# A change to a kernel

A Trainium2 kernel in raw Bass. Each change is traced through the code before it is run; then its result is given, and at the end why.

## The inputs

From the reference program:

~~~python
kernel_name = 'mk_adj_preln_d2_adj_r2_13adc2'
~~~

The reference program's inputs, by name, type and shape:

~~~text
x: float32 [2048, 512]
adj: float32 [2048, 2048]
L0_gnn_W_seq: float32 [512, 512]
L0_gnn_a1: float32 [32]
L0_gnn_a2: float32 [32]
L0_gnn_W_out: float32 [512, 512]
L0_gnn_b_out: float32 [512]
L1_gnn_adj_scaling_factor: float32 []
L1_gnn_weight: float32 [512, 512]
L1_gnn_wgt_alpha: float32 []
L1_gnn_act_alpha: float32 []
L1_gnn_act_alpha2: float32 []
~~~

## The kernel

This version passes the check below. Parts that the changes do not touch are left out, as marked.

~~~python
from contextlib import ExitStack
import concourse.bass as bass
from concourse import mybir
F32 = mybir.dt.float32
F16 = mybir.dt.float16
BF16 = mybir.dt.bfloat16
FP8 = mybir.dt.float8e4
U8 = mybir.dt.uint8
U32 = mybir.dt.uint32
ALU = mybir.AluOpType
ACT = mybir.ActivationFunctionType
AXX = mybir.AxisListType.X
RMAX = bass.bass_isa.ReduceOp.max
RADD = bass.bass_isa.ReduceOp.add
P = 128
SLOPE = 0.2
EPS = 1e-5
ACT_LEVELS = 15.0
WGT_LEVELS = 7.0
MAGIC = 1.5 * 2.0 ** 23
SHARP = 2.0 ** 100
VTOP = 2.0 ** 15
ONE8 = 0x38
MONE8 = 0xB8
def gat_block_kernel(nc, x, adj, w_seq, a1, a2, w_out, b_out, adj_sf, w_l1, wgt_alpha, act_alpha, act_alpha2, out):
    N, D = x.shape
    DH = a1.shape[0]
    H = D // DH
    NT = N // P
    KC = D // P
    HP = 2
    NPAIR = H // HP
    NHALF = 2
    HN = N // NHALF
    HT = HN // P
# ... lines 36 to 45 stand in the diff
        def sb(name, shape, dt):
            return ctx.enter_context(nc.sbuf_tensor(name, shape, dt))
        def sem(name):
            return ctx.enter_context(nc.semaphore(name))
        adjT = sb("adjT", [P, NT, N], U8)
        seqh = sb("seqh", [P, NT, H, DH], F32)
        region = sb("region", [P, 16384], F32)
        vparts = sb("vparts", [P, 2, NT, HP * HC], F16)
        s1row = sb("s1row", [P, NHALF, HP, HN], F32)
        wout = sb("wout", [P, KC, D], F32)
        wq = sb("wq", [P, KC, D], BF16)
        vtmp = sb("vtmp", [P, 2, NT, HP, C], F32)
# ... lines 58 to 64 stand in the diff
        s12 = sb("s12", [P, NT, 2 * H], F32)
        avals = sb("avals", [P, NT, H], F32)
        bvals = sb("bvals", [P, NT, H], F32)
        tvals = sb("tvals", [P, NT, H], F32)
        tmpn = sb("tmpn", [P, NT, H], F32)
        uvals = sb("uvals", [P, NT, H, 2], F32)
        negs2 = sb("negs2", [P, 2, HP, NT], F32)
        sharp2 = sb("sharp2", [P, 2, HP, NT], F32)
# ... lines 73 to 79 stand in the diff
        par = sb("par", [P, 32], F32)
        lnst = sb("lnst", [P, 2, 6], F32)
        lnmv = sb("lnmv", [P, 2, 2], F32)
        lnve = sb("lnve", [P, 2], F32)
        lnrs = sb("lnrs", [P, 2], F32)
        lnrq = sb("lnrq", [P, 2], F32)
        lnnm = sb("lnnm", [P, 2], F32)
        cut = [0]
        def carve(n):
            cut[0] += n
            return region[:, cut[0] - n:cut[0]]
        adjf = carve(2 * N).rearrange("p (b n) -> p b n", b=2)
        adjb = carve(N).bitcast(BF16).rearrange("p (b n) -> p b n", b=2)
        xs = carve(2 * D).rearrange("p (b n) -> p b n", b=2)
        hs = carve(2 * D).rearrange("p (b n) -> p b n", b=2)
        hT = carve(2 * D).rearrange("p (b c n) -> p b c n", b=2, c=KC)
# ... lines 96 to 109 stand in the diff
        x1 = carve(NT * D).rearrange("p (t n) -> p t n", t=NT)
        supq = carve(NT * D // 2).bitcast(BF16).rearrange("p (t n) -> p t n", t=NT)
        hidT = carve(2 * D).rearrange("p (b c n) -> p b c n", b=2, c=KC)
        zs = carve(2 * D).rearrange("p (b n) -> p b n", b=2)
        es = carve(2 * D).rearrange("p (b n) -> p b n", b=2)
        h2 = carve(2 * D).rearrange("p (b n) -> p b n", b=2)
# ... lines 116 to 118 left out
        us = vflat[:, 4 * D:8 * D].bitcast(F32).rearrange("p (b n) -> p b n", b=2)
        outs = s1row[:].rearrange("p a b c -> p (a b c)")[:, 0:4 * D].rearrange("p (b n) -> p b n", b=4)
        bank = [ctx.enter_context(nc.psum_tensor(f"bank{i}", [P, 512], F32)) for i in range(8)]
        (SF, WA_, AA, AA2, WSUM, WMEAN, WNMEAN, WSS, WVAR, WSCALE, QS, RSF, SUPC, OUTC, GV, ONE_, IV,
         NHALFC, EPSC, NMAGIC, WSTD, T0, T1, HALFN) = range(24)
# ... lines 124 to 135 stand in the diff
        x_in = [sem(f"x_in{b}") for b in range(2)]
        adj_in = [sem(f"adj_in{b}") for b in range(2)]
        s1row_in = [sem(f"s1row_in{f}") for f in range(NHALF)]
        out_done = [sem(f"out_done{b}") for b in range(4)]
        def settled(eng):
            eng.sem_inc(S["gate"])
        block = ctx.enter_context(nc.Block())
        A_STEPS = NT + 3
# ... lines 144 to 165 stand in the diff
            for g in range(4):
                sp.dma_start(s1_dram.rearrange("h (c g n) -> g h c n", g=4, n=P)[g],
                             s1T[32 * g:32 * g + H, :, :]).then_inc(S["s1_stored"], 16)
            sp.wait_ge(S["s1_stored"], 64)
            sp.wait_ge(S["wq_ready"], 1)
            def row_load(f, pair):
                src = s1_dram[bass.ds(pair * HP, HP), f * HN:(f + 1) * HN]
                sp.dma_start(s1row[:, f, :, :], src.partition_broadcast(P)).then_inc(s1row_in[f], 16)
            for f in range(NHALF):
                row_load(f, 0)
            with sp.Fori(1, NPAIR) as pair:
# ... lines 177 to 183 stand in the diff
            sp.wait_ge(S["x1_loaded"], 64)
            for t in range(NT):
                sp.wait_ge(S["fin_done"], t + 1)
                sp.dma_start(out[t * P:(t + 1) * P, :], outs[:, t % 4, :]).then_inc(out_done[t % 4], 16)
            for b in range(4):
                sp.wait_ge(out_done[b], 16 * NT // 4)
        @block.gpsimd
        def _(pool):
            pool.memset(identf[:], 0.0).then_inc(S["idf_zero"], 1)
            pool.memset(identb[:], 0.0).then_inc(S["idb_zero"], 1)
            pool.memset(pc(NHALFC), -0.5).then_inc(S["const_ready"], 1)
            pool.memset(pc(NMAGIC), -MAGIC).then_inc(S["const_ready"], 1)
            pool.wait_ge(S["idf_zero"], 1)
            pool.affine_select(out=identf[:], in_=identf[:], compare_op=ALU.not_equal, fill=1.0, base=0,
                               pattern=[[-1, P]], channel_multiplier=1).then_inc(S["const_ready"], 1)
# ... lines 199 to 206 stand in the diff
                pool.tensor_scalar(lnve[:, b:b + 1], lnmv[:, b, 1:2], EPS, None, ALU.add).then_inc(S[ve], 1)
                pool.wait_ge(S[ve], t + 1)
                pool.tensor_tensor(lnrs[:, b:b + 1], lnve[:, b:b + 1], pc(NHALFC), ALU.pow).then_inc(S[rs], 1)
                pool.wait_ge(S[rs], t + 1)
                r = lnrs
                if quant:
                    pool.tensor_tensor(lnrq[:, b:b + 1], lnrs[:, b:b + 1], pc(QS), ALU.mult).then_inc(S[rq], 1)
                    pool.wait_ge(S[rq], t + 1)
# ... lines 215 to 289 stand in the diff
                pool.wait_ge(S["comb_mul"], unit + 1)
# ... lines 291 to 310 stand in the diff
            for t in range(C_STEPS):
                u = t - 3
# ... lines 313 to 323 left out
                if 0 <= u < NT:
# ... lines 325 to 327 left out
                    pool.tensor_scalar(qb[:, u % 2, :], h2[:, u % 2, :], -MAGIC, None, ALU.add).then_inc(S["qb_ready"], 1)
        @block.scalar
        def _(act):
            for t in range(A_STEPS):
                b = t % 2
                u = t - 3
                if 0 <= u < NT:
# ... lines 335 to 344 stand in the diff
                    act.wait_ge(adj_in[b], 16 * (t // 2 + 1))
                    if t >= 2:
                        act.wait_ge(S["adjp_hi"], t - 1)
                    act.activation(adjb[:, b, :], adjf[:, b, :], ACT.Copy, accum_out=deg[:, t:t + 1]).then_inc(S["adj_cast"], 1)
                    act.wait_ge(S["nm_ready"], t + 1)
                    if t >= 2:
                        act.wait_ge(S["hTp_ready"], t - 1)
                    act.activation(hs[:, b, :], xs[:, b, :], ACT.Relu, bias=lnnm[:, b:b + 1],
                                   scale=lnrs[:, b:b + 1]).then_inc(S["h_ready"], 1)
                u = t - 1
                if 0 <= u < NT:
                    act.wait_ge(S["adjp_lo"], u + 1)
                    act.activation(adjT[:, 0:8, u * P:(u + 1) * P],
                                   bank[5][:].bitcast(BF16).rearrange("p (t n) -> p t n", t=8),
                                   ACT.Copy, scale=float(MONE8)).then_inc(S["adjT_lo"], 1)
            act.wait_ge(S["s1Tp_ready"], 1)
            act.activation(s1T[:], bank[7][:].rearrange("p (c n) -> p c n", c=KC), ACT.Copy).then_inc(S["s1T_copied"], 1)
            act.wait_ge(S["prep_dve"], 1)
# ... lines 363 to 384 stand in the diff
                    act.wait_ge(S["min_ready"], u + 1)
                    act.activation(es[:, u % 2, :], es[:, u % 2, :], ACT.Exp).then_inc(S["e_ready"], 1)
# ... lines 387 to 400 left out
                if 0 <= u < NT:
                    act.wait_ge(S["u_up"], u + 1)
                    act.activation(supq[:, u, :], us[:, u % 2, :], ACT.Identity, bias=pc(NMAGIC)).then_inc(S["sup_ready"], 1)
                u = t - 3
                if 0 <= u < NT:
                    act.wait_ge(S["cnm"], u + 1)
                    if u >= 2:
                        act.wait_ge(S["qb_ready"], u - 1)
                    act.activation(h2[:, u % 2, :], x1[:, u, :], ACT.Relu, bias=lnnm[:, u % 2:u % 2 + 1],
# ... lines 410 to 432 stand in the diff
                    dve.wait_ge(x_in[b], 16 * (t // 2 + 1))
                    dve.bn_stats(lnst[:, b, :], xs[:, b, :]).then_inc(S["bn_done"], 1)
                    dve.wait_ge(S["bn_done"], t + 1)
# ... lines 436 to 446 stand in the diff
                    dve.tensor_scalar(empty[:, t:t + 1], deg[:, t:t + 1], 0.5, None, ALU.is_lt).then_inc(S["empty_done"], 1)
                    dve.wait_ge(S["empty_done"], t + 1)
                    dve.tensor_scalar(adjb[:, b, :], adjb[:, b, :], empty[:, t:t + 1], None, ALU.add).then_inc(S["adj_fixed"], 1)
                u = t - 1
                if 0 <= u < NT:
                    dve.wait_ge(S["hTp_ready"], u + 1)
                    if u >= 2:
                        dve.wait_ge(S["seqp_ready"], u - 1)
                    dve.tensor_copy(hT[:, u % 2], bank[u % 2][:].rearrange("p (c n) -> p c n", c=KC)).then_inc(S["hT_ready"], 1)
                    dve.wait_ge(S["adjp_hi"], u + 1)
# ... lines 457 to 466 stand in the diff
            def link(ins):
                chain[0] += 1
                ins.then_inc(S["prep_pool"], 1)
                dve.wait_ge(S["prep_pool"], chain[0])
            link(dve.tensor_tensor(avals[:], s12[:, :, H:2 * H], s2max, ALU.subtract))
            link(dve.tensor_scalar(bvals[:], avals[:], SLOPE, None, ALU.mult))
# ... lines 473 to 529 stand in the diff
                if 0 <= u < NT:
                    dve.wait_ge(S["e_ready"], u + 1)
                    dve.wait_ge(S["r_ready"], u + 1)
                    dve.scalar_tensor_tensor(x1[:, u, :], es[:, u % 2, :], -1.0, x1[:, u, :], ALU.add, ALU.add).then_inc(S["x1_ready"], 1)
# ... lines 534 to 563 left out
            for t in range(NT):
# ... lines 565 to 567 left out
                dve.scalar_tensor_tensor(outs[:, t % 4, :], bank[t % 8][:], fscale[:, t:t + 1], x1[:, t, :],
                                         ALU.mult, ALU.add).then_inc(S["fin_done"], 1)
# ... lines 570 to 576 stand in the diff
                    pe.wait_ge(S["h_ready"], u + 1)
                    if u >= 2:
                        pe.wait_ge(S["hT_ready"], u - 1)
                    for c in range(KC):
                        ins = pe.transpose(bank[u % 2][:, c * P:(c + 1) * P], hs[:, u % 2, c * P:(c + 1) * P], identf[:])
                    ins.then_inc(S["hTp_ready"], 1)
                    pe.wait_ge(S["adj_fixed"], u + 1)
                    for half, (full, done) in enumerate((("adjp_lo", "adjT_lo"), ("adjp_hi", "adjT_hi"))):
# ... lines 585 to 587 left out
                        for j in range(8):
                            ins = pe.transpose(dst[:, j * P:(j + 1) * P],
                                               adjb[:, u % 2, (8 * half + j) * P:(8 * half + j + 1) * P], identb[:])
                        ins.then_inc(S[full], 1)
                u = t - 2
                if 0 <= u < NT:
                    pe.wait_ge(S["hT_ready"], u + 1)
                    if u >= 2:
# ... lines 596 to 601 stand in the diff
                    ins.then_inc(S["seqp_ready"], 1)
            pe.wait_ge(S["seqd_done"], NT)
            for c in range(KC):
                ins = pe.transpose(bank[7][:, c * P:(c + 1) * P],
                                   s12[:, 4 * c:4 * c + 4, :].rearrange("p t k -> p (t k)"), identf[:])
            ins.then_inc(S["s1Tp_ready"], 1)
# ... lines 608 to 643 stand in the diff
                    pe.wait_ge(S["qb_ready"], u + 1)
                    if u >= 2:
                        pe.wait_ge(S["qT_ready"], u - 1)
                    dst = bank[4 + u % 2][:, 0:D // 2].bitcast(BF16)
                    for c in range(KC):
                        ins = pe.transpose(dst[:, c * P:(c + 1) * P], qb[:, u % 2, c * P:(c + 1) * P], identb[:])
                    ins.then_inc(S["qTp_ready"], 1)
                u = t
                if u < NT:
                    if u >= 2:
                        pe.wait_ge(S["hidT_ready"], u - 1)
                    for c in range(KC):
                        ins = pe.transpose(bank[u % 2][:, c * P:(c + 1) * P],
# ... lines 657 to 659 left out
                if 0 <= u < NT:
# ... lines 661 to 663 left out
                    for c in range(KC):
                        ins = pe.matmul(bank[6 + u % 2][:], qT[:, u % 2, c, :], wq[:, c, :], start=c == 0, stop=c == KC - 1)
                    ins.then_inc(S["up_ready"], 1)
                u = t - 1
                if 0 <= u < NT:
# ... lines 669 to 671 left out
                    for c in range(KC):
                        ins = pe.matmul(bank[2 + u % 2][:], hidT[:, u % 2, c, :], wout[:, c, :], start=c == 0, stop=c == KC - 1)
                    ins.then_inc(S["zsum_ready"], 1)
            pe.wait_ge(S["sup_ready"], NT)
            for t in range(NT):
                if t >= 8:
                    pe.wait_ge(S["fin_done"], t - 7)
                for jt in range(NT):
                    ins = pe.matmul(bank[t % 8][:], adjT8[:, jt, t * P:(t + 1) * P], supq[:, jt, :],
# ... lines 681 to 701 left out
~~~

## The check

Each version is built for the chip and then run in the instruction-level simulator with its race detector on. The run must end, and the outputs must be finite and agree with the reference within bounds. A version can fail by a data race, a semaphore race, a deadlock, NaN or inf, wrong values, a read of memory that it has not written, or a refusal by the build. The simulator fills memory that was never written with NaN and refuses most reads of bytes that still belong to an earlier tile.

## Change 1, to the kernel above

~~~diff
--- before.py
+++ after.py
@@ -36,10 +36,12 @@
     C = DH + 1
     HC = 2 * 2 * C
     JG = 4
-    NG = HP * NT // JG
+    UG = NT // JG
+    NG = HP * UG
+    RING = NHALF * UG
     BODY = 2 * NHALF
     NU = NPAIR * NHALF
-    ACT_OF = [3, 2, 3, 2, 3, 2, 3, 2]
+    ACT_OF = [3, 2, 2, 3, 2, 2, 3, 2]
     assert NG == HT == 8 and len(ACT_OF) == NG
     ACT_UNIT = sum(ACT_OF)
     with ExitStack() as ctx:
@@ -58,7 +60,7 @@
         sums = sb("sums", [P, 2, HT, HP, 2, C], F32)
         comb = sb("comb", [P, HT, HP, C], F32)
         rden = sb("rden", [P, HT, HP], F32)
-        minus1 = sb("minus1", [P, HT, HP], F32)
+        tmps = sb("tmps", [P, NT, H], F32)
         identf = sb("identf", [P, P], F32)
         identb = sb("identb", [P, P], BF16)
         brow = sb("brow", [P, D], F32)
@@ -73,7 +75,6 @@
         s1T = sb("s1T", [P, KC, P], F32)
         maxes = sb("maxes", [P, H + 1], F32)
         gmaxes = sb("gmaxes", [P, H + 1], F32)
-        vmax = sb("vmax", [P, NT], F32)
         deg = sb("deg", [P, NT], F32)
         empty = sb("empty", [P, NT], F32)
         fscale = sb("fscale", [P, NT], F32)
@@ -96,14 +97,16 @@
         WA = D + 2 * H
         wseq = carve(KC * WA).rearrange("p (c n) -> p c n", c=KC)
         assert cut[0] <= 16384
-        prod = region[:, 0:KC * D].rearrange("p (c h d) -> p c h d", c=KC, h=H)
+        prods = [vparts[:].rearrange("p a b c -> p (a b c)")[:, 2 * KC * D:4 * KC * D].bitcast(F32),
+                 vtmp[:].rearrange("p a t h c -> p (a t h c)")[:, 0:KC * D]]
+        prods = [v.rearrange("p (c h d) -> p c h d", c=KC, h=H) for v in prods]
         w1raw = vparts[:].rearrange("p a b c -> p (a b c)")[:, 0:2 * KC * D].bitcast(F32)
         w1tmp = s1row[:].rearrange("p a b c -> p (a b c)")[:, 0:KC * D]
         arow = s1row[:].rearrange("p a b c -> p (a b c)")[:, KC * D:KC * D + 2 * DH].rearrange(
             "p (a d) -> p a d", a=2)
-        masks8 = region[:].bitcast(U8).rearrange("p (f h t n) -> p f h t n", f=NHALF, h=HP, t=NT)
-        masks = region[:].bitcast(FP8).rearrange("p (f h t n) -> p f h t n", f=NHALF, h=HP, t=NT)
-        masksw = region[:].bitcast(U32).rearrange("p (f h t n) -> p f h t n", f=NHALF, h=HP, t=NT)
+        masks8 = region[:].bitcast(U8).rearrange("p (s h t n) -> p s h t n", s=RING, h=HP, t=JG)
+        masks = region[:].bitcast(FP8).rearrange("p (s h t n) -> p s h t n", s=RING, h=HP, t=JG)
+        masksw = region[:].bitcast(U32).rearrange("p (s h t n) -> p s h t n", s=RING, h=HP, t=JG)
         adjTw = adjT[:].rearrange("p t n -> p (t n)").bitcast(U32).rearrange("p (t n) -> p t n", t=NT)
         adjT8 = adjT[:].rearrange("p t n -> p (t n)").bitcast(FP8).rearrange("p (t n) -> p t n", t=NT)
         cut[0] = 0
@@ -124,12 +127,12 @@
         def pc(i):
             return par[:, i:i + 1]
         s1_dram = nc.dram_tensor("s1_rows", (H, N), F32, kind="Internal").ap()
-        names = """wseq_in arow_in par_in w1_in wout_in brow_in const_ready idf_zero idb_zero prod1 prod2 wa1 wa_ready
+        names = """wseq_in arow_in par_in w1_in wout_in brow_in const_ready idf_zero idb_zero prod0 prod1 wa_half wmax_done wa1
             bn_done stats_ready ve_done rstd_done rq_done nm_ready h_ready hTp_ready hT_ready seqp_ready seq_done seqd_done
             adj_cast empty_done adj_fixed adjp_lo adjp_hi adjT_lo adjT_hi
-            wsum_done wred_done wnm_done wss_done wred2_done wstd_done wchain wq_ready params_ready
+            wsum_done wred_done wnm_done wss_done wred2_done wstd_done wchain wq_link wq_ready params_ready
             maxes_ready gmax_ready prep_dve prep_act prep_pool s1Tp_ready s1T_copied s1_stored vals_ready
-            staged pchain mask_free act_masks masks_made masks_ready bank_full evac_done comb_mul comb_add rden_done r_free
+            staged value_chain mask_free act_masks masks_made masks_ready bank_full evac_done comb_mul comb_add rden_done r_free s2_staged region_left
             x1_loaded hidp_ready hidT_ready z_ready zsum_ready min_ready e_ready r_ready x1_ready cbn_done cstats_ready
             cve crs crq cnm h2_ready h2_up qb_ready qTp_ready qT_ready up_ready u_ready u_up sup_ready fin_full fin_done gate""".split()
         S = {n: sem(n) for n in names}
@@ -144,22 +147,22 @@
         C_STEPS = NT + 8
         @block.sync
         def _(sp):
+            sp.dma_start(xs[:, 0, :], x[0:P, :]).then_inc(x_in[0], 16)
+            for a, v in enumerate((a1, a2)):
+                sp.dma_start(arow[:, a, :], v.rearrange("(a n) -> a n", a=1).broadcast_to((P, DH))).then_inc(S["arow_in"], 16)
             sp.dma_start(wseq[:, :, 0:D], w_seq.rearrange("(c p) n -> p c n", p=P)).then_inc(S["wseq_in"], 16)
-            sp.dma_start(xs[:, 0, :], x[0:P, :]).then_inc(x_in[0], 16)
-            sp.dma_start(arow[:, 0, :], a1.rearrange("(a n) -> a n", a=1).broadcast_to((P, DH))).then_inc(S["arow_in"], 16)
-            sp.dma_start(arow[:, 1, :], a2.rearrange("(a n) -> a n", a=1).broadcast_to((P, DH))).then_inc(S["arow_in"], 16)
+            sp.dma_start(xs[:, 1, :], x[P:2 * P, :]).then_inc(x_in[1], 16)
             for i, v in ((SF, adj_sf), (WA_, wgt_alpha), (AA, act_alpha), (AA2, act_alpha2)):
                 sp.dma_start(pc(i), v.broadcast_to((P, 1))).then_inc(S["par_in"], 16)
-            sp.dma_start(xs[:, 1, :], x[P:2 * P, :]).then_inc(x_in[1], 16)
-            sp.dma_start(w1raw.rearrange("p (c n) -> p c n", c=KC),
-                         w_l1.rearrange("(c p) n -> p c n", p=P)).then_inc(S["w1_in"], 16)
-            sp.wait_ge(S["wa1"], 1)
             for t in range(NT):
                 if t >= 2:
                     sp.wait_ge(S["h_ready"], t - 1)
                     sp.dma_start(xs[:, t % 2, :], x[t * P:(t + 1) * P, :]).then_inc(x_in[t % 2], 16)
                     sp.wait_ge(S["adj_cast"], t - 1)
                 sp.dma_start(adjf[:, t % 2, :], adj[t * P:(t + 1) * P, :]).then_inc(adj_in[t % 2], 16)
+                if t == 2:
+                    sp.dma_start(w1raw.rearrange("p (c n) -> p c n", c=KC),
+                                 w_l1.rearrange("(c p) n -> p c n", p=P)).then_inc(S["w1_in"], 16)
             sp.dma_start(wout[:], w_out.rearrange("(c p) n -> p c n", p=P)).then_inc(S["wout_in"], 16)
             sp.dma_start(brow[:], b_out.rearrange("(a n) -> a n", a=1).broadcast_to((P, D))).then_inc(S["brow_in"], 16)
             sp.wait_ge(S["s1T_copied"], 1)
@@ -177,7 +180,7 @@
                 for f in range(NHALF):
                     sp.wait_ge(S["masks_ready"], pair * (2 * NG) + (f - 1) * NG)
                     row_load(f, pair)
-            sp.wait_ge(S["mask_free"], NU + 1)
+            sp.wait_ge(S["mask_free"], RING + (NU - 1) * UG)
             for c in range(4):
                 sp.dma_start(x1[:, 4 * c:4 * c + 4, :],
                              x.rearrange("(t p) n -> p t n", p=P)[:, 4 * c:4 * c + 4, :]).then_inc(S["x1_loaded"], 16)
@@ -199,8 +202,14 @@
             pool.wait_ge(S["idb_zero"], 1)
             pool.affine_select(out=identb[:], in_=identb[:], compare_op=ALU.not_equal, fill=1.0, base=0,
                                pattern=[[-1, P]], channel_multiplier=1).then_inc(S["const_ready"], 1)
-            pool.memset(minus1[:], -1.0).then_inc(S["const_ready"], 1)
-            pool.wait_ge(S["const_ready"], 5)
+            pool.wait_ge(S["const_ready"], 4)
+            pool.wait_ge(S["wseq_in"], 16)
+            pool.wait_ge(S["arow_in"], 32)
+            wv = wseq[:, :, 0:D].rearrange("p c (h d) -> p c h d", h=H)
+            def times_a2():
+                for c in range(KC):
+                    ins = pool.tensor_tensor(prods[1][:, c], wv[:, c], arow[:, 1:2, :].to_broadcast([P, H, DH]), ALU.mult)
+                ins.then_inc(S["prod1"], 1)
             def norm_scalars(t, stats, ve, rs, rq, nm, quant):
                 b = t % 2
                 pool.wait_ge(S[stats], t + 1)
@@ -215,75 +224,77 @@
                     r = lnrq
                 pool.tensor_scalar(lnnm[:, b:b + 1], lnmv[:, b, 0:1], r[:, b:b + 1], -1.0,
                                    ALU.mult, ALU.mult).then_inc(S[nm], 1)
-            for t in range(NT):
-                if t >= 2:
-                    pool.wait_ge(S["h_ready"], t - 1)
-                norm_scalars(t, "stats_ready", "ve_done", "rstd_done", None, "nm_ready", False)
-                if t == 1:
-                    pool.wait_ge(S["wsum_done"], 1)
-                    pool.partition_all_reduce(pc(WMEAN), pc(WSUM), P, RADD).then_inc(S["wred_done"], 1)
-                    pool.wait_ge(S["wred_done"], 1)
-                    pool.tensor_scalar(pc(WNMEAN), pc(WMEAN), -1.0 / (D * D), None, ALU.mult).then_inc(S["wnm_done"], 1)
-                if t == 4:
-                    pool.wait_ge(S["wss_done"], 1)
-                    pool.partition_all_reduce(pc(WVAR), pc(WSS), P, RADD).then_inc(S["wred2_done"], 1)
             chain = [0]
             def link(ins):
                 chain[0] += 1
                 ins.then_inc(S["wchain"], 1)
                 pool.wait_ge(S["wchain"], chain[0])
-            pool.wait_ge(S["par_in"], 64)
-            pool.wait_ge(S["wred2_done"], 1)
-            link(pool.tensor_scalar(pc(WVAR), pc(WVAR), 1.0 / (D * D - 1), None, ALU.mult))
-            link(pool.tensor_tensor(pc(WSTD), pc(WVAR), pc(NHALFC), ALU.pow))
-            link(pool.memset(pc(ONE_), -1.0))
-            link(pool.tensor_tensor(pc(T0), pc(WA_), pc(ONE_), ALU.pow))
-            link(pool.tensor_scalar(pc(WSCALE), pc(WSTD), pc(T0), WGT_LEVELS, ALU.mult, ALU.mult))
-            link(pool.tensor_tensor(pc(T1), pc(AA), pc(ONE_), ALU.pow))
-            link(pool.tensor_scalar(pc(QS), pc(T1), ACT_LEVELS, None, ALU.mult))
-            link(pool.tensor_tensor(pc(T1), pc(AA2), pc(ONE_), ALU.pow))
-            link(pool.tensor_scalar(pc(T0), pc(AA), pc(WA_), 1.0 / WGT_LEVELS, ALU.mult, ALU.mult))
-            link(pool.tensor_tensor(pc(SUPC), pc(T0), pc(T1), ALU.mult))
-            link(pool.tensor_tensor(pc(RSF), pc(SF), pc(ONE_), ALU.pow))
-            link(pool.tensor_scalar(pc(T0), pc(RSF), pc(SF), -1.0 / ACT_LEVELS, ALU.mult, ALU.mult))
-            link(pool.tensor_tensor(pc(OUTC), pc(T0), pc(AA2), ALU.mult))
-            link(pool.tensor_scalar(w1tmp, w1raw, pc(WNMEAN), pc(WSCALE), ALU.add, ALU.mult))
-            link(pool.tensor_scalar(w1tmp, w1tmp, -WGT_LEVELS, WGT_LEVELS, ALU.max, ALU.min))
-            link(pool.tensor_scalar(w1tmp, w1tmp, MAGIC, None, ALU.add))
-            pool.tensor_scalar(wq[:].rearrange("p c n -> p (c n)"), w1tmp, -MAGIC, None, ALU.add).then_inc(S["wq_ready"], 1)
+            def weight_scalars():
+                pool.wait_ge(S["par_in"], 64)
+                pool.wait_ge(S["wred2_done"], 1)
+                link(pool.tensor_scalar(pc(WVAR), pc(WVAR), 1.0 / (D * D - 1), None, ALU.mult))
+                link(pool.tensor_tensor(pc(WSTD), pc(WVAR), pc(NHALFC), ALU.pow))
+                link(pool.memset(pc(ONE_), -1.0))
+                link(pool.tensor_tensor(pc(T0), pc(WA_), pc(ONE_), ALU.pow))
+                pool.tensor_scalar(pc(WSCALE), pc(WSTD), pc(T0), WGT_LEVELS, ALU.mult, ALU.mult).then_inc(S["wstd_done"], 1)
+                link(pool.tensor_tensor(pc(T1), pc(AA), pc(ONE_), ALU.pow))
+                link(pool.tensor_scalar(pc(QS), pc(T1), ACT_LEVELS, None, ALU.mult))
+                link(pool.tensor_tensor(pc(T1), pc(AA2), pc(ONE_), ALU.pow))
+                pool.wait_ge(S["wstd_done"], 1)
+                link(pool.tensor_scalar(pc(T0), pc(AA), pc(WA_), 1.0 / WGT_LEVELS, ALU.mult, ALU.mult))
+                link(pool.tensor_tensor(pc(SUPC), pc(T0), pc(T1), ALU.mult))
+                link(pool.tensor_tensor(pc(RSF), pc(SF), pc(ONE_), ALU.pow))
+                link(pool.tensor_scalar(pc(T0), pc(RSF), pc(SF), -1.0 / ACT_LEVELS, ALU.mult, ALU.mult))
+                pool.tensor_tensor(pc(OUTC), pc(T0), pc(AA2), ALU.mult).then_inc(S["params_ready"], 1)
+            for t in range(NT):
+                if t >= 2:
+                    pool.wait_ge(S["h_ready"], t - 1)
+                norm_scalars(t, "stats_ready", "ve_done", "rstd_done", None, "nm_ready", False)
+                if t == 0:
+                    times_a2()
+                if t == 5:
+                    pool.wait_ge(S["wsum_done"], 1)
+                    pool.partition_all_reduce(pc(WMEAN), pc(WSUM), P, RADD).then_inc(S["wred_done"], 1)
+                    pool.wait_ge(S["wred_done"], 1)
+                    pool.tensor_scalar(pc(WNMEAN), pc(WMEAN), -1.0 / (D * D), None, ALU.mult).then_inc(S["wnm_done"], 1)
+                if t == 7:
+                    pool.wait_ge(S["wss_done"], 1)
+                    pool.partition_all_reduce(pc(WVAR), pc(WSS), P, RADD).then_inc(S["wred2_done"], 1)
+                if t == 8:
+                    weight_scalars()
             pool.sem_inc(S["r_free"])
-            pool.wait_ge(S["maxes_ready"], 2)
+            pool.wait_ge(S["maxes_ready"], 1)
             pool.partition_all_reduce(gmaxes[:], maxes[:], P, RMAX).then_inc(S["gmax_ready"], 1)
             pool.wait_ge(S["vals_ready"], 1)
-            def stage(pair, buf, base):
+            VC = 3
+            def stage(pair, buf):
                 heads = bass.ds(pair * HP, HP)
                 if not isinstance(pair, int) or pair > 0:
-                    pool.wait_ge(S["staged"], pair)
+                    pool.wait_ge(S["staged"], pair * UG)
                     settled(pool)
-                pool.tensor_copy(negs2[:, buf].rearrange("p h t -> p t h"), tmpn[:, :, heads])
+                pool.tensor_copy(negs2[:, buf].rearrange("p h t -> p t h"), tmpn[:, :, heads]).then_inc(S["s2_staged"], 1)
+                pool.tensor_copy(sharp2[:, buf].rearrange("p h t -> p t h"), tmps[:, :, heads]).then_inc(S["s2_staged"], 1)
                 parts = vparts[:, buf].rearrange("p t (h a l c) -> p a l t h c", h=HP, a=2, l=2)
                 for a, vals in enumerate((avals, bvals)):
                     pool.tensor_copy(vtmp[:, a, :, :, DH], vals[:, :, heads])
-                    pool.tensor_tensor(vtmp[:, a, :, :, 0:DH], seqh[:, :, heads, :],
-                                       vals[:, :, heads].unsqueeze(3).to_broadcast([P, NT, HP, DH]),
-                                       ALU.mult).then_inc(S["pchain"], 1)
-                pool.wait_ge(S["pchain"], base + 2)
+                    pool.tensor_copy(parts[:, a, 0, :, :, DH], vals[:, :, heads])
+                for g in range(UG):
+                    tiles = slice(g * JG, (g + 1) * JG)
+                    for a, vals in enumerate((avals, bvals)):
+                        factor = vals[:, tiles, heads].unsqueeze(3).to_broadcast([P, JG, HP, DH])
+                        pool.tensor_tensor(vtmp[:, a, tiles, :, 0:DH], seqh[:, tiles, heads, :], factor, ALU.mult)
+                        ins = pool.tensor_tensor(parts[:, a, 0, tiles, :, 0:DH], seqh[:, tiles, heads, :], factor, ALU.mult)
+                        ins.then_inc(S["value_chain"], 1)
+                    pool.wait_ge(S["value_chain"], pair * (VC * UG) + (g * VC + 2))
+                    settled(pool)
+                    pool.tensor_tensor(parts[:, 0, 1, tiles], vtmp[:, 0, tiles], parts[:, 0, 0, tiles],
+                                       ALU.subtract).then_inc(S["value_chain"], 1)
+                    pool.tensor_tensor(parts[:, 1, 1, tiles], vtmp[:, 1, tiles], parts[:, 1, 0, tiles],
+                                       ALU.subtract).then_inc(S["staged"], 1)
+            def combine(unit, pair, f):
+                heads = bass.ds(pair * HP, HP)
+                pool.wait_ge(S["evac_done"], unit * HT + 2 * HT)
                 settled(pool)
-                for a in range(2):
-                    pool.tensor_copy(parts[:, a, 0], vtmp[:, a]).then_inc(S["pchain"], 1)
-                pool.wait_ge(S["pchain"], base + 4)
-                settled(pool)
-                for a in range(2):
-                    last = pool.tensor_tensor(parts[:, a, 1], vtmp[:, a], parts[:, a, 0], ALU.subtract)
-                    if a == 0:
-                        last.then_inc(S["pchain"], 1)
-                pool.wait_ge(S["pchain"], base + 5)
-                settled(pool)
-                pool.tensor_scalar(sharp2[:, buf], negs2[:, buf], -SHARP, None, ALU.mult).then_inc(S["staged"], 1)
-            def combine(unit, pair, f):
-                pool.wait_ge(S["evac_done"], unit * HT + HT + 1)
-                settled(pool)
-                heads = bass.ds(pair * HP, HP)
                 pool.tensor_tensor(sums[:, f], sums[:, f],
                                    uvals[:, f * HT:(f + 1) * HT, heads, :].unsqueeze(4).to_broadcast([P, HT, HP, 2, C]),
                                    ALU.mult).then_inc(S["comb_mul"], 1)
@@ -291,20 +302,18 @@
                 pool.wait_ge(S["r_free"], unit + 1)
                 settled(pool)
                 pool.tensor_tensor(comb[:], sums[:, f, :, :, 0, :], sums[:, f, :, :, 1, :], ALU.add).then_inc(S["comb_add"], 1)
-                pool.wait_ge(S["comb_add"], unit + 1)
-                pool.tensor_tensor(rden[:], comb[:, :, :, DH], minus1[:], ALU.pow).then_inc(S["rden_done"], 1)
                 pool.wait_ge(S["rden_done"], unit + 1)
                 settled(pool)
-                pool.tensor_tensor(seqh[:, f * HT:(f + 1) * HT, heads, 0:DH], comb[:, :, :, 0:DH],
+                pool.tensor_tensor(seqh[:, f * HT:(f + 1) * HT, heads, :], comb[:, :, :, 0:DH],
                                    rden[:].unsqueeze(3).to_broadcast([P, HT, HP, DH]), ALU.mult).then_inc(S["r_free"], 1)
-            stage(0, 0, 0)
-            stage(1, 1, 5)
+            stage(0, 0)
+            stage(1, 1)
             with pool.Fori(0, NPAIR // 2 - 1) as body:
                 p0 = body * 2
                 for w in range(2):
                     for f in range(NHALF):
                         combine((p0 + w) * NHALF + f, p0 + w, f)
-                    stage(p0 + (w + 2), w, (p0 + (w + 2)) * 5)
+                    stage(p0 + (w + 2), w)
             for pair in range(NPAIR - 2, NPAIR):
                 for f in range(NHALF):
                     combine(pair * NHALF + f, pair, f)
@@ -335,10 +344,10 @@
                     act.wait_ge(S["seqp_ready"], u + 1)
                     act.activation(seqh[:, u, :, :], bank[2 + u % 2][:].rearrange("p (h d) -> p h d", h=H),
                                    ACT.Copy).then_inc(S["seq_done"], 1)
-                if t == 0:
+                if t == 4:
                     act.wait_ge(S["w1_in"], 16)
                     act.activation(w1tmp, w1raw, ACT.Copy, accum_out=pc(WSUM)).then_inc(S["wsum_done"], 1)
-                if t == 3:
+                if t == 6:
                     act.wait_ge(S["wnm_done"], 1)
                     act.activation(w1tmp, w1raw, ACT.Square, bias=pc(WNMEAN), accum_out=pc(WSS)).then_inc(S["wss_done"], 1)
                 if t < NT:
@@ -363,22 +372,21 @@
             act.activation(avals[:], avals[:], ACT.Exp).then_inc(S["prep_act"], 1)
             act.activation(bvals[:], bvals[:], ACT.Exp).then_inc(S["prep_act"], 1)
             act.activation(uvals[:], uvals[:], ACT.Exp).then_inc(S["prep_act"], 1)
-            act.wait_ge(S["mask_free"], 2)
             with act.Fori(0, NPAIR // 2) as body:
                 p0 = body * 2
                 for j in range(BODY):
                     w, f = j // NHALF, j % NHALF
                     unit = p0 * NHALF + j
-                    act.wait_ge(S["mask_free"], unit + 1)
                     act.wait_ge(s1row_in[f], p0 * 16 + (16 * w + 16))
-                    act.wait_ge(S["staged"], p0 + (w + 1))
-                    settled(act)
-                    for g in range(NG):
-                        h, j0 = g // (NG // HP), g % (NG // HP) * JG
-                        for jt in range(j0, j0 + ACT_OF[g]):
-                            act.activation(masks[:, f, h, jt, :], s1row[:, f, h, :], ACT.Sigmoid,
-                                           bias=sharp2[:, w, h, jt:jt + 1], scale=SHARP,
-                                           saturate=False).then_inc(S["act_masks"], 1)
+                    act.wait_ge(S["s2_staged"], p0 * 2 + (2 * w + 2))
+                    for g in range(UG):
+                        act.wait_ge(S["mask_free"], unit * UG + (g + 1))
+                        settled(act)
+                        for h in range(HP):
+                            for jt in range(ACT_OF[g * HP + h]):
+                                act.activation(masks[:, f * UG + g, h, jt, :], s1row[:, f, h, :], ACT.Sigmoid,
+                                               bias=sharp2[:, w, h, g * JG + jt:g * JG + jt + 1], scale=SHARP,
+                                               saturate=False).then_inc(S["act_masks"], 1)
             for t in range(C_STEPS):
                 u = t - 3
                 if 0 <= u < NT:
@@ -410,23 +418,28 @@
                                    scale=lnrq[:, u % 2:u % 2 + 1]).then_inc(S["h2_ready"], 1)
         @block.vector
         def _(dve):
-            dve.wait_ge(S["wseq_in"], 16)
-            dve.wait_ge(S["arow_in"], 32)
-            wv = wseq[:, :, 0:D].rearrange("p c (h d) -> p c h d", h=H)
-            for a in range(2):
-                if a:
-                    dve.wait_ge(S["prod2"], a)
+            def score_columns():
+                dve.wait_ge(S["wseq_in"], 16)
+                dve.wait_ge(S["arow_in"], 32)
+                wv = wseq[:, :, 0:D].rearrange("p c (h d) -> p c h d", h=H)
                 for c in range(KC):
-                    ins = dve.tensor_tensor(prod[:, c], wv[:, c],
-                                            arow[:, a:a + 1, :].to_broadcast([P, H, DH]), ALU.mult)
-                ins.then_inc(S["prod1"], 1)
-                dve.wait_ge(S["prod1"], a + 1)
-                for c in range(KC):
-                    ins = dve.tensor_reduce(wseq[:, c, D + a * H:D + (a + 1) * H], prod[:, c], AXX, ALU.add)
-                ins.then_inc(S["prod2"], 1)
-                if a:
-                    dve.wait_ge(S["prod2"], 2)
-                    dve.memset(pc(EPSC), EPS).then_inc(S["wa1"], 1)
+                    ins = dve.tensor_tensor(prods[0][:, c], wv[:, c], arow[:, 0:1, :].to_broadcast([P, H, DH]), ALU.mult)
+                ins.then_inc(S["prod0"], 1)
+                dve.tensor_reduce(maxes[:, H:H + 1], wseq[:, :, 0:D], mybir.AxisListType.XY, ALU.max,
+                                  apply_absolute_value=True).then_inc(S["wmax_done"], 1)
+                for a in range(2):
+                    dve.wait_ge(S[f"prod{a}"], 1)
+                    for c in range(KC):
+                        ins = dve.tensor_reduce(wseq[:, c, D + a * H:D + (a + 1) * H], prods[a][:, c], AXX, ALU.add)
+                ins.then_inc(S["wa1"], 1)
+            def quantise_weights():
+                dve.wait_ge(S["wstd_done"], 1)
+                dve.tensor_scalar(w1tmp, w1raw, pc(WNMEAN), pc(WSCALE), ALU.add, ALU.mult).then_inc(S["wq_link"], 1)
+                dve.wait_ge(S["wq_link"], 1)
+                dve.tensor_scalar(w1tmp, w1tmp, -WGT_LEVELS, WGT_LEVELS, ALU.max, ALU.min).then_inc(S["wq_link"], 1)
+                dve.wait_ge(S["wq_link"], 2)
+                dve.tensor_scalar(wq[:].rearrange("p c n -> p (c n)"), w1tmp, MAGIC, -MAGIC, ALU.add, ALU.add
+                                  ).then_inc(S["wq_ready"], 1)
             for t in range(A_STEPS):
                 b = t % 2
                 if t < NT:
@@ -436,11 +449,13 @@
                     if t >= 2:
                         dve.wait_ge(S["nm_ready"], t - 1)
                     dve.bn_aggr(lnmv[:, b, :], lnst[:, b, :]).then_inc(S["stats_ready"], 1)
+                if t == 0:
+                    score_columns()
+                if t == 11:
+                    quantise_weights()
                 u = t - 3
                 if 0 <= u < NT:
-                    dve.wait_ge(S["seq_done"], u + 1)
-                    dve.tensor_reduce(vmax[:, u:u + 1], seqh[:, u, :, :], mybir.AxisListType.XY, ALU.max,
-                                      apply_absolute_value=True)
+                    dve.wait_ge(S["seqp_ready"], u + 1)
                     dve.tensor_copy(s12[:, u, :], bank[4 + 3 * (u % 2)][:, 0:2 * H]).then_inc(S["seqd_done"], 1)
                 if t < NT:
                     dve.wait_ge(S["adj_cast"], t + 1)
@@ -457,10 +472,11 @@
                     dve.tensor_scalar(adjT[:, 8:16, u * P:(u + 1) * P],
                                       bank[6][:].bitcast(BF16).rearrange("p (t n) -> p t n", t=8),
                                       float(MONE8), None, ALU.mult).then_inc(S["adjT_hi"], 1)
-            dve.sem_inc(S["evac_done"])
+            dve.sem_inc(S["evac_done"], HT)
             dve.wait_ge(S["seqd_done"], NT)
             dve.tensor_reduce(maxes[:, 0:H], s12[:, :, H:2 * H].rearrange("p t h -> p h t"), AXX, ALU.max).then_inc(S["maxes_ready"], 1)
-            dve.tensor_reduce(maxes[:, H:H + 1], vmax[:], AXX, ALU.max).then_inc(S["maxes_ready"], 1)
+            dve.tensor_scalar(tmpn[:], s12[:, :, H:2 * H], -1.0, None, ALU.mult)
+            dve.tensor_scalar(tmps[:], s12[:, :, H:2 * H], SHARP, None, ALU.mult)
             dve.wait_ge(S["gmax_ready"], 1)
             s2max = gmaxes[:, 0:H].unsqueeze(1).to_broadcast([P, NT, H])
             chain = [0]
@@ -473,57 +489,73 @@
             link(dve.tensor_tensor(tvals[:], s12[:, :, 0:H], s2max, ALU.add))
             link(dve.tensor_scalar(uvals[:, :, :, 0], tvals[:], 0.0, 1.0 - SLOPE, ALU.min, ALU.mult))
             dve.tensor_scalar(uvals[:, :, :, 1], tvals[:], 0.0, SLOPE - 1.0, ALU.max, ALU.mult).then_inc(S["prep_dve"], 1)
-            link(dve.tensor_scalar(tmpn[:], s12[:, :, H:2 * H], -1.0, None, ALU.mult))
-            link(dve.tensor_scalar(pc(GV), gmaxes[:, H:H + 1], 1.0, 1.0 / VTOP, ALU.max, ALU.mult))
+            link(dve.tensor_scalar(pc(GV), gmaxes[:, H:H + 1], D / VTOP, 1.0 / VTOP, ALU.mult, ALU.max))
             link(dve.reciprocal(pc(IV), pc(GV)))
             dve.wait_ge(S["prep_act"], 3)
-            dve.wait_ge(S["wq_ready"], 1)
+            dve.wait_ge(S["params_ready"], 1)
             link(dve.tensor_scalar(avals[:], avals[:], pc(IV), None, ALU.mult))
             link(dve.tensor_scalar(bvals[:], bvals[:], pc(IV), None, ALU.mult))
             link(dve.tensor_scalar(uvals[:, :, :, 1], uvals[:, :, :, 1], -1.0, None, ALU.mult))
             link(dve.tensor_scalar(fscale[:], empty[:], -1.0, 1.0, ALU.mult, ALU.add))
             dve.tensor_scalar(fscale[:], fscale[:], pc(OUTC), None, ALU.mult).then_inc(S["vals_ready"], 1)
-            def mask_group(unit, w, f, g):
-                h, j0 = g // (NG // HP), g % (NG // HP) * JG
-                for jt in range(j0 + ACT_OF[g], j0 + JG):
-                    ins = dve.tensor_scalar(masks8[:, f, h, jt, :], s1row[:, f, h, :], negs2[:, w, h, jt:jt + 1],
+            def own_masks(unit, w, f, g, h):
+                for jt in range(ACT_OF[g * HP + h], JG):
+                    ins = dve.tensor_scalar(masks8[:, f * UG + g, h, jt, :], s1row[:, f, h, :],
+                                            negs2[:, w, h, g * JG + jt:g * JG + jt + 1],
                                             float(ONE8), ALU.is_ge, ALU.mult)
                 ins.then_inc(S["masks_made"], 1)
-                dve.wait_ge(S["masks_made"], unit * NG + g + 1)
-                dve.wait_ge(S["act_masks"], unit * ACT_UNIT + sum(ACT_OF[:g + 1]))
-                dve.tensor_tensor(masksw[:, f, h, j0:j0 + JG, :], masksw[:, f, h, j0:j0 + JG, :],
-                                  adjTw[:, j0:j0 + JG, f * HN // 4:(f + 1) * HN // 4],
+            def adjacency(unit, f, g, h):
+                n = g * HP + h
+                dve.wait_ge(S["masks_made"], unit * NG + (n + 1))
+                dve.wait_ge(S["act_masks"], unit * ACT_UNIT + sum(ACT_OF[:n + 1]))
+                dve.tensor_tensor(masksw[:, f * UG + g, h], masksw[:, f * UG + g, h],
+                                  adjTw[:, g * JG:(g + 1) * JG, f * HN // 4:(f + 1) * HN // 4],
                                   ALU.bitwise_and).then_inc(S["masks_ready"], 1)
             def evacuate(unit, f, it):
-                dve.wait_ge(S["bank_full"], unit * HT + it + 1)
+                if it < HT - 1:
+                    dve.wait_ge(S["bank_full"], unit * (HT - 1) + (it + 1))
+                else:
+                    dve.wait_ge(S["mask_free"], unit * UG + (UG + RING))
                 dve.tensor_reduce(sums[:, f, it].rearrange("p h a c -> p (h a) c"),
                                   bank[it][:, 0:HP * HC].rearrange("p (k l c) -> p k c l", k=HP * 2, l=2),
                                   AXX, ALU.add).then_inc(S["evac_done"], 1)
-            def unit_waits(pair, f, unit):
-                dve.wait_ge(S["mask_free"], unit + 1)
+            def reciprocals(unit):
+                dve.wait_ge(S["comb_add"], unit + 1)
+                dve.reciprocal(rden[:], comb[:, :, :, DH]).then_inc(S["rden_done"], 1)
+            def unit_masks(unit, pair, w, f, evac, recip):
                 dve.wait_ge(s1row_in[f], pair * 16 + 16)
-                dve.wait_ge(S["staged"], pair + 1)
-            def unit_steps(unit, pair, j, more):
-                f, nj = j % NHALF, (j + 1) % BODY
-                nf, nw = nj % NHALF, nj // NHALF
-                if more:
-                    unit_waits(pair + (1 if nf == 0 else 0), nf, unit + 1)
-                for g in range(NG):
-                    if more:
-                        mask_group(unit + 1, nw, nf, g)
-                    if g == 0:
-                        dve.wait_ge(S["r_free"], unit + 1)
-                    evacuate(unit, f, g)
-            dve.wait_ge(S["mask_free"], 2)
-            unit_waits(0, 0, 1)
-            for g in range(NG):
-                mask_group(0, 0, 0, g)
-            with dve.Fori(0, NPAIR // 2 - 1) as body:
-                p0 = body * 2
+                dve.wait_ge(S["s2_staged"], pair * 2 + 2)
+                for g in range(UG):
+                    its = iter(range(HT)) if evac and g == UG - 1 else iter(())
+                    def two_evacuations():
+                        for it in (next(its, None), next(its, None)):
+                            if it is not None:
+                                evacuate(unit - 1, 1 - f, it)
+                    dve.wait_ge(S["mask_free"], unit * UG + (g + 1))
+                    own_masks(unit, w, f, g, 0)
+                    if evac and g == UG - 1:
+                        dve.wait_ge(S["r_free"], unit)
+                    two_evacuations()
+                    own_masks(unit, w, f, g, 1)
+                    two_evacuations()
+                    adjacency(unit, f, g, 0)
+                    two_evacuations()
+                    adjacency(unit, f, g, 1)
+                    two_evacuations()
+                    if recip and g == 0:
+                        reciprocals(unit - 2)
+            unit_masks(0, 0, 0, 0, False, False)
+            unit_masks(1, 0, 0, 1, True, False)
+            unit_masks(2, 1, 1, 0, True, True)
+            unit_masks(3, 1, 1, 1, True, True)
+            with dve.Fori(1, NPAIR // 2) as body:
                 for j in range(BODY):
-                    unit_steps(p0 * NHALF + j, p0 + j // NHALF, j, True)
-            for j in range(BODY):
-                unit_steps(NU - BODY + j, NPAIR - 2 + j // NHALF, j, j < BODY - 1)
+                    unit_masks(body * BODY + j, body * 2 + j // NHALF, j // NHALF, j % NHALF, True, True)
+            reciprocals(NU - 2)
+            dve.wait_ge(S["r_free"], NU)
+            for it in range(HT):
+                evacuate(NU - 1, 1, it)
+            reciprocals(NU - 1)
             dve.wait_ge(S["brow_in"], 16)
             for t in range(C_STEPS):
                 u = t - 3
@@ -570,7 +602,6 @@
         @block.tensor
         def _(pe):
             pe.wait_ge(S["const_ready"], 4)
-            pe.wait_ge(S["wa1"], 1)
             for t in range(A_STEPS):
                 u = t - 1
                 if 0 <= u < NT:
@@ -596,6 +627,8 @@
                         pe.wait_ge(S["seqd_done"], u - 1)
                     for c in range(KC):
                         pe.matmul(bank[2 + u % 2][:], hT[:, u % 2, c, :], wseq[:, c, 0:D], start=c == 0, stop=c == KC - 1)
+                    if u == 0:
+                        pe.wait_ge(S["wa1"], 1)
                     for c in range(KC):
                         ins = pe.matmul(bank[4 + 3 * (u % 2)][:, 0:2 * H], hT[:, u % 2, c, :],
                                         wseq[:, c, D:WA], start=c == 0, stop=c == KC - 1)
@@ -608,36 +641,40 @@
             pe.wait_ge(S["s1T_copied"], 1)
             pe.wait_ge(S["adjT_lo"], NT)
             pe.wait_ge(S["adjT_hi"], NT)
-            for c in range(NHALF):
-                pe.transpose(bank[7][:, c * P:(c + 1) * P], identf[:], identf[:]).then_inc(S["mask_free"], 1)
+            pe.transpose(bank[7][:, 0:P], identf[:], identf[:]).then_inc(S["region_left"], 1)
+            pe.wait_ge(S["region_left"], 1)
+            pe.sem_inc(S["mask_free"], RING)
             with pe.Fori(0, NPAIR // 2) as body:
                 p0 = body * 2
                 for j in range(BODY):
                     w, f = j // NHALF, j % NHALF
                     unit = p0 * NHALF + j
-                    pe.wait_ge(S["masks_ready"], unit * NG + NG)
-                    pe.wait_ge(S["staged"], p0 + (w + 1))
-                    if j == 0:
-                        pe.wait_ge(S["evac_done"], unit * HT + 1)
-                    for it in range(HT):
-                        if j > 0:
-                            pe.wait_ge(S["evac_done"], unit * HT + (it - HT + 2))
-                        settled(pe)
-                        heads_b = vparts[:, w].rearrange("p t (h a n) -> p t h a n", h=HP, a=2)
-                        out_b = bank[it][:, 0:HP * HC].rearrange("p (h a n) -> p h a n", h=HP, a=2)
-                        for jt in range(NT):
-                            for h in range(HP):
-                                pe.matmul(bank[it][:, h * HC:(h + 1) * HC], masks[:, f, h, jt, it * P:(it + 1) * P],
-                                          vparts[:, w, jt, h * HC:(h + 1) * HC],
-                                          start=jt == 0 and h == 0, stop=False, skip_group_check=True)
-                            ins = pe.matmul(out_b[:, :, 1, :], adjT8[:, jt, f * HN + it * P:f * HN + (it + 1) * P],
-                                            heads_b[:, jt, :, 1, :], start=False, stop=jt == NT - 1, skip_group_check=True)
-                        ins.then_inc(S["bank_full"], 1)
-                    pe.wait_ge(S["bank_full"], unit * HT + HT)
-                    pe.sem_inc(S["mask_free"], 1)
+                    parts_b = vparts[:, w].rearrange("p t (h a n) -> p t h a n", h=HP, a=2)
+                    for g in range(UG):
+                        pe.wait_ge(S["masks_ready"], unit * NG + HP * (g + 1))
+                        pe.wait_ge(S["staged"], p0 * UG + (w * UG + g + 1))
+                        for it in range(HT):
+                            if g == 0:
+                                pe.wait_ge(S["evac_done"], unit * HT + (it + 1))
+                            if g == 0 or it == 0:
+                                settled(pe)
+                            out_b = bank[it][:, 0:HP * HC].rearrange("p (h a n) -> p h a n", h=HP, a=2)
+                            for jt in range(JG):
+                                key = g * JG + jt
+                                for h in range(HP):
+                                    pe.matmul(bank[it][:, h * HC:(h + 1) * HC],
+                                              masks[:, f * UG + g, h, jt, it * P:(it + 1) * P],
+                                              vparts[:, w, key, h * HC:(h + 1) * HC],
+                                              start=key == 0 and h == 0, stop=False, skip_group_check=True)
+                                ins = pe.matmul(out_b[:, :, 1, :], adjT8[:, key, f * HN + it * P:f * HN + (it + 1) * P],
+                                                parts_b[:, key, :, 1, :], start=False, stop=key == NT - 1,
+                                                skip_group_check=True)
+                            if g == UG - 1 and it < HT - 1:
+                                ins.then_inc(S["bank_full"], 1)
+                        ins.then_inc(S["mask_free"], 1)
             pe.wait_ge(S["r_free"], NU + 1)
             pe.wait_ge(S["wout_in"], 16)
-            pe.wait_ge(S["evac_done"], NU * HT + 1)
+            pe.wait_ge(S["evac_done"], NU * HT + HT)
             for t in range(C_STEPS):
                 u = t - 5
                 if 0 <= u < NT:
~~~

### Trace

1. Hunks in order.
- Constants: `UG`=4, `NG`=8, `RING`=8, new `ACT_OF`, sum 20 as before. `NT`=16, `HT`=8.
- `minus1` becomes `tmps`; `vmax` removed.
- `prods[0]` aliases `vparts`, `prods[1]` aliases `vtmp`; masks become a ring of 8 slots in `region`.
- Semaphore names renamed and added.
- sync: loads reordered, `wa1` wait removed, `w1raw` load moved to t==2; final `mask_free` wait.
- - pool: `const_ready` 4, `times_a2`, `weight_scalars` at t==8, `stage` per group, `combine` without the `pow` for `rden`.
- act: weight statistics at t==4 and 6; masks per group.
- dve: `score_columns`, `quantise_weights`, `seq_done` wait replaced by `seqp_ready`, `tmpn`/`tmps` moved, new mask loop, `reciprocals`.
- pe: `wa1` wait moved; `region_left`; group-outer matmul loop.

2. Sizes. `KC`=4, D=512, N=2048; `s12` four tiles × 2H = 128 gives H=16, DH=32, C=33, HC=132. `vparts` row: 2·16·264 = 8448 F16; `w1raw` 0:4096, `prods[0]` 4096:8192, disjoint and inside. `vtmp` row: 2·16·2·33 = 2112 ≥ 2048. Ring: 8·2·4·1024 B = 65536 B, exactly `region`. `tmps` adds 1024 B, removals free 128 B; small growth.

3. Is `wseq` loaded before PE's first `bank[2]` matmul, with `wa1` now awaited later? PE waits `hT_ready` ≥ 1, made by DVE at t=1, after DVE's `wait_ge(S["wseq_in"], 16)` at t=0. That chain closes it. Columns D:WA are guarded by `wa1` at u==0. `wa1` sits on the last of eight reduces; the Trainium skill, PSUM — Partial Sum Buffer, calls the VectorE queue strict FIFO, and PE is the reader, so a completion increment on the last covers them.

4. `arow` and `w1tmp` in `s1row`: 2048:2112 and 0:2048, disjoint. `s1row` row loads follow `wq_ready`, given on DVE at t=11 after `score_columns`, which waited `prod1`. Both `arow` readers are finished.

5. Weight chain for deadlock. Sync t==2 issues `w1raw` after `h_ready` ≥ 1, `adj_cast` ≥ 1. Act t=4 sums; pool t=5 waits `h_ready` 4 (act t=3), `wsum_done`; act t=6 waits `wnm_done` from pool t=5; pool t=7 waits `wss_done`; pool t=8 gives `wstd_done`; DVE t=11 consumes. Each producer sits at an earlier step, so no cycle. DVE's write of `w1tmp` follows `wstd_done`, which follows `wss_done`, act's last write. `pc(T0)` is rewritten only after `pool.wait_ge(S["wstd_done"], 1)`. `wred2_done` is awaited in `weight_scalars`. `par_in` gets four increments, awaited at 64.

6. The removed `dve.wait_ge(S["seq_done"], u + 1)`. Act reads `bank[2 + u % 2]` into `seqh` and increments `seq_done`. PE rewrites that bank at u+2 with `start=c == 0`, after `pe.wait_ge(S["seqd_done"], u - 1)` under `if u >= 2:`. Before the change, `seqd_done` u+1 implied `seq_done` u+1. Now it implies only `seqp_ready`. The hunk's context shows `seqd_done` directly before the matmul loop; line 596, between `if u >= 2:` (595) and that wait, is the hunk's first context line, so the block holds that single wait: the hunk starts at 596 and its first line is the `seqd_done` wait. PE has no direct `seq_done` wait.

7. Is there an indirect order? PE step t writes u=t−2; the tile to be read is u−2 = t−4, which act copies at its step t−1 (u = step−3), at the top of that step. At PE step t, first block, tile t−1 < NT: `pe.wait_ge(S["h_ready"], t)`, incremented by act's Relu in act step t−1, issued after the `seqh` copy of step t−1 on the same queue. So for t ≤ 16 the `h_ready` wait follows a later act instruction; with the strict-FIFO ScalarE queue this is an order by queue position only.
Last trip: t=17, u=15, writes `bank[3]`; the first block is skipped since 16 is not < NT. The tile to be read is 13, copied at act step 16. PE's waits at t=17: `hT_ready` ≥ 16 (DVE step 16, after `hTp_ready` 16, `seqp_ready` 14) and `seqd_done` ≥ 14 (DVE step 16, after `seqp_ready` 14). Act events known to DVE by then: `adj_cast` 16 and, through `hTp_ready` 16, `h_ready` 16 (both act step 15). Known to PE: `h_ready` 16 (act step 15); the `adjT_lo` wait in lines 585 to 587 is left out, and at PE step 16 (tile 15) it can need at most tile 14's copy, act step 15, since tile 15's copy follows `adjp_lo` 16 from that very step. Nothing from act step 16 reaches PE. Act's read of `bank[3]` for tile 13 and PE's overwrite for tile 15 are unordered: both are released by `seqp_ready` 14 and DVE work. A PSUM race, present on every schedule as a missing edge.

8. A later reader of `seqh`: pool `stage` waits `vals_ready`, after `prep_act` 3, act instructions later than all copies. Ordered by queue.

9. `maxes`. Column H is written at DVE t=0 with `wmax_done`, never awaited; pool waits `maxes_ready` 1 from a much later DVE instruction. `tmpn`, `tmps` carry no increment; `vals_ready` follows many linked DVE ops. Both close only by queue order on DVE.

10. `mask_free`. Starts at 8; PE adds 1 per group. Producers at unit n, group g, need 4n+g+1: unit 2, g 0 needs 9, PE's unit 0 group 0, slot 0. Correct slot. `evacuate` it=7 of unit 0 needs 12, all four groups. `bank_full` gives 7 per unit, waits 7n+it+1. Sync waits 8+(NU−1)·4: unit NU−2 done, unit 15 (slots 4–7, bytes 32768–65535) may still be read. `x1` covers 16·512·4 = 32768 B from `cut[0] = 0`, slots 0–3 only, last used by unit 14. That fits exactly.

11. `evac_done` starts at 8. PE unit n bank it needs 8n+it+1, the evacuation of unit n−1 bank it. `combine` needs 8n+16. DVE at unit n, g=3 waits `r_free` ≥ n, combine n−2, which needs `rden_done` n−1 from `reciprocals(unit - 2)` at g=0 of that unit, needing `comb_add`, needing evacuations done in unit n−1. No cycle; `sums[:, f]` of unit n−3 is free.

12. `stage(p+2)` overwrites `negs2`, `sharp2`, `vparts[:, w]` after both combines of pair p, which follow PE's completion of those units. `value_chain` 3 per group, `staged` 1 per group; counts match PE's `p0*UG + w*UG + g + 1`. The wait `pair*12 + g*3 + 2` could count the subtract of g−1 alongside; all g·3+2 increments issued so far are needed, so it is exact. The `vtmp` products without increments are same-engine neighbours, a lesser risk.

13. PSUM accumulation: one `start` per bank per unit; eight banks are separate. `GV` bound uses D·max|w|, a looser scale for F16 parts, a possible precision loss of secondary rank. The bound ignores that h can exceed 1, but is loose enough.

14. Weighing. The phase-A race on `bank[3]` at PE step 17 is met first and rests on printed lines. Same-engine gaps and precision rank below. The forecast is a data race.

Verdict before the run: it fails with a data race (chance of passing: 14 in 100).

### Result

The version failed with a data race.

~~~text
PsumBankConflict: PSUM bank conflict (core 0): PE WRITE(bank3) and the earlier Activation READ(bank3) both use PSUM bank 3, partitions 0-31, and nothing orders them: the earlier instruction is Activation instruction #63 and engine PE is only synchronized with Activation instructions through #62.
Prior Instruction I-1228 : ACT Activation wait:S[seqp_ready]>=14 out=[dt.float32@seqh_set+6656:[[8192, 128], [1, 512]]] in=[dt.float32@bank3_set:[[512, 128], [1, 512]], 0, 1, 0] func=ActivationFunctionType.Copy  update:S[seq_done]++1
Current Instruction I-3647 :  PE Matmult wait:S[seqd_done]>=14 out=[dt.float32@bank3_set:[[512, 128], [1, 512]]] in=[dt.float32@region_set+9216:[[16384, 128], [1, 512]], dt.float32@region_set+8704:[[16384, 128], [1, 128]]] start_tensor_calc=True stop_tensor_calc=False tile_size=(128, 128) tile_position=(0, 0) 
~~~

## Trying a fix

Steps 6 and 7 of the trace found this fault: `wait:S[seqd_done]>=14` on I-3647 is the wait for tile 15, I-1228 is the copy of tile 13, and PE is synchronized only through Activation instruction #62, one short of #63. PE needs a `seq_done` wait of its own.

~~~diff
--- before.py
+++ after.py
@@ -626,4 +626,5 @@
                     if u >= 2:
                         pe.wait_ge(S["seqd_done"], u - 1)
+                        pe.wait_ge(S["seq_done"], u - 1)
                     for c in range(KC):
                         pe.matmul(bank[2 + u % 2][:], hT[:, u % 2, c, :], wseq[:, c, 0:D], start=c == 0, stop=c == KC - 1)
~~~

At `u` = 15 the new wait asks for `seq_done` 14, the increment of the `bank3` copy itself; every earlier pair is covered likewise. The awaited copy needs only `seqp_ready` 14 and earlier steps, so no cycle arises, and no memory is added. The remaining risk is a second fault behind this one: the dropped `EPSC` memset, if a left-out line reads it, or the new value scale. The attention counts recount cleanly, so a pass is more likely. Chance of passing: 77 in 100.

The patched version passed the check.

The run confirms that a direct wait on `seq_done` closes the reported conflict, and it shows no second fault; the patched version was not run on a chip. The patch cures the fault with one line and keeps the whole change. It gives up TensorE's freedom to start that matmul before ScalarE's copy ends, which was the fault. Restoring VectorE's `seq_done` wait would also mend it, at the cost of a line of the change.

## Why change 1 failed

The rule that decides the case is in the Trainium skill, PSUM — Partial Sum Buffer: two engines on one bank and quadrant at once raise a collision error, and the reader mostly gets wrong data. Before the change, VectorE's `dve.wait_ge(S["seq_done"], u + 1)` protected these lines, because it let `seqd_done` stand for ScalarE's copy too. A chip would be harmed when ScalarE lags so far that TensorE's matmul for tile 15 starts before the copy of tile 13 ends.

The trace in hindsight. Steps 6 and 7 decided it, and the run bears them out.

Step 1 is false in "sum 20 as before": the new `ACT_OF` sums to 19. This does no harm, because `ACT_UNIT` and the waits on `act_masks` are computed from the list. Step 6 is false where it puts line 596 between `if u >= 2:` and the `seqd_done` wait: line 596 is that wait, as the step goes on to say. Step 13 is false in that the bound ignores that h can exceed 1: the squares of a normalised row sum to at most D, so its absolute values also sum to at most D, and D·max|w| bounds the product. Step 10 is right: with `NU` = 16 the wait is 8 + 15·4 = 68, which covers units 0 to 14 = NU−2.

Step 7 had to reason about the left-out `adjT_lo` wait; the message agrees with its result.

The patched version keeps the orders by queue position of steps 8, 9 and 12; the check accepts them, which does not settle them on a chip. It also keeps the `GV` scale of step 13, whose values agreed with the reference within the check's bounds.

To carry over. When a wait is removed or retargeted on one engine, list every other engine that used that engine's later increment as proof of the removed event. Run the last loop trips by hand, because guarded blocks that gave an indirect order are skipped there.
